# Uneven early/late split of output scaling and storing at the end of the recurrence

A Trainium2 kernel in raw Bass, reviewed for correctness before it was run.

## The reference

~~~python
import numpy as np
import jax
import jax.numpy as jnp
def _softmax(x, axis=-1):
    return jax.nn.softmax(x, axis=axis)
def _gelu(x):
    return jax.nn.gelu(x, approximate=True)
def _silu(x):
    return jax.nn.silu(x)
def _sigmoid(x):
    return jax.nn.sigmoid(x)
def _layernorm(x, axis=-1, eps=1e-05):
    m = jnp.mean(x, axis=axis, keepdims=True)
    v = jnp.var(x, axis=axis, keepdims=True)
    return (x - m) / jnp.sqrt(v + eps)
def _scatter_add(tgt, idx, src, axis=0):
    return tgt.at[idx].add(src)
def _segment_sum(src, seg, n):
    return jax.ops.segment_sum(src, seg, n)
kernel_name = 'mk_seq_preln_d1_jaxref_r8_a8868f'
def setup_inputs(seed: int=0):
    np.random.seed(seed)
    _w = jnp.asarray
    def _L0_attn_setup():
        import jax, jax.numpy as jnp
        import numpy as np
        B, T, D = (4, 256, 128)
        H, Kd = (4, 32)
        Vd = 64
        KEY_DIM, VAL_DIM = (H * Kd, H * Vd)
        CONV = 4
        EPS = 1e-06
        LN_EPS = 1e-05
        def _layernorm(x, g, b):
            m = jnp.mean(x, -1, keepdims=True)
            v = jnp.mean((x - m) ** 2, -1, keepdims=True)
            return (x - m) * jax.lax.rsqrt(v + LN_EPS) * g + b
        def _rmsnorm(x, w):
            return x * jax.lax.rsqrt(jnp.mean(x * x, -1, keepdims=True) + EPS) * w
        def _l2norm(x):
            return x * jax.lax.rsqrt(jnp.sum(x * x, -1, keepdims=True) + EPS)
        def _causal_conv_silu(x, w):
            t = x.shape[1]
            xp = jnp.pad(x, ((0, 0), (CONV - 1, 0), (0, 0)))
            y = xp[:, 0:t, :] * w[:, 0]
            for i in range(1, CONV):
                y = y + xp[:, i:i + t, :] * w[:, i]
            return jax.nn.silu(y)
        def _gated_delta_rule(q, k, v, g, beta):
            qT = jnp.moveaxis(q, 1, 0)
            kT = jnp.moveaxis(k, 1, 0)
            vT = jnp.moveaxis(v, 1, 0)
            gT = jnp.moveaxis(g, 1, 0)
            bT = jnp.moveaxis(beta, 1, 0)
            S0 = jnp.zeros((q.shape[0], H, Kd, Vd), q.dtype)
            def step(S, inp):
                q_t, k_t, v_t, g_t, b_t = inp
                S = S * jnp.exp(g_t)[..., None, None]
                kv = jnp.einsum('bhk,bhkv->bhv', k_t, S)
                delta = (v_t - kv) * b_t[..., None]
                S = S + k_t[..., :, None] * delta[..., None, :]
                o = jnp.einsum('bhk,bhkv->bhv', q_t, S)
                return (S, o)
            _, o = jax.lax.scan(step, S0, (qT, kT, vT, gT, bT))
            return jnp.moveaxis(o, 0, 1)
        def _forward(x, ln1_g, ln1_b, ln2_g, ln2_b, rms_in_w, Wq, Wk, Wv, conv_q_w, conv_k_w, conv_v_w, Wa, dt_bias, A_log, Wb, Wg, o_norm_w, Wo, W2, b2):
            b, t, _ = x.shape
            h = _layernorm(x, ln1_g, ln1_b)
            h = _rmsnorm(h, rms_in_w)
            q = _causal_conv_silu(h @ Wq, conv_q_w).reshape(b, t, H, Kd)
            k = _causal_conv_silu(h @ Wk, conv_k_w).reshape(b, t, H, Kd)
            v = _causal_conv_silu(h @ Wv, conv_v_w).reshape(b, t, H, Vd)
            q = _l2norm(q) * Kd ** (-0.5)
            k = _l2norm(k)
            g = -jnp.exp(A_log) * jax.nn.softplus(h @ Wa + dt_bias)
            beta = jax.nn.sigmoid(h @ Wb)
            o = _gated_delta_rule(q, k, v, g, beta)
            gate = (h @ Wg).reshape(b, t, H, Vd)
            o = _rmsnorm(o, o_norm_w) * jax.nn.silu(gate)
            enc = o.reshape(b, t, VAL_DIM) @ Wo
            x = x + enc
            h2 = _layernorm(x, ln2_g, ln2_b)
            x_out = jax.nn.gelu(h2 @ W2 + b2, approximate=False) + x
            return x_out
        key = jax.random.key(seed)
        ks = jax.random.split(key, 16)
        r = lambda k, shp, s=0.02: jax.random.normal(k, shp, dtype=jnp.float32) * s
        return {'x': jax.random.normal(ks[0], (B, T, D), dtype=jnp.float32), 'ln1_g': jnp.ones((D,), jnp.float32), 'ln1_b': jnp.zeros((D,), jnp.float32), 'ln2_g': jnp.ones((D,), jnp.float32), 'ln2_b': jnp.zeros((D,), jnp.float32), 'rms_in_w': jnp.ones((D,), jnp.float32), 'Wq': r(ks[1], (D, KEY_DIM)), 'Wk': r(ks[2], (D, KEY_DIM)), 'Wv': r(ks[3], (D, VAL_DIM)), 'conv_q_w': r(ks[4], (KEY_DIM, CONV), 0.3), 'conv_k_w': r(ks[5], (KEY_DIM, CONV), 0.3), 'conv_v_w': r(ks[6], (VAL_DIM, CONV), 0.3), 'Wa': r(ks[7], (D, H)), 'dt_bias': r(ks[8], (H,), 0.5), 'A_log': jnp.log(jax.random.uniform(ks[9], (H,), minval=1.0, maxval=16.0)), 'Wb': r(ks[10], (D, H)), 'Wg': r(ks[11], (D, VAL_DIM)), 'o_norm_w': jnp.ones((Vd,), jnp.float32), 'Wo': r(ks[12], (VAL_DIM, D)), 'W2': r(ks[13], (D, D)), 'b2': jnp.zeros((D,), jnp.float32)}
    _L0_attn_in = _L0_attn_setup()
    def _L0_ffn_setup():
        import jax, jax.numpy as jnp
        import numpy as np
        BLOCK = 16
        _GRID = jnp.array([0.0, 0.5, 1.0, 1.5, 2.0, 3.0, 4.0, 6.0], dtype=jnp.float32)
        _MID = jnp.array([0.25, 0.75, 1.25, 1.75, 2.5, 3.5, 5.0], dtype=jnp.float32)
        def fp4_quant_dequant(x):
            shape = x.shape
            xb = x.reshape(shape[:-1] + (shape[-1] // BLOCK, BLOCK))
            scale = jnp.max(jnp.abs(xb), axis=-1, keepdims=True) / 6.0
            scale = jnp.maximum(scale, jnp.float32(1e-12))
            xn = xb / scale
            idx = jnp.searchsorted(_MID, jnp.abs(xn))
            q = _GRID[idx] * jnp.sign(xn) * scale
            return q.reshape(shape)
        def fp4_linear(x, w):
            xq = fp4_quant_dequant(x)
            wq = fp4_quant_dequant(w)
            return jnp.einsum('bsk,nk->bsn', xq, wq)
        key = jax.random.key(seed)
        k1, k2, k3, k4 = jax.random.split(key, 4)
        H, I = (128, 352)
        x = jax.random.normal(k1, (4, 512, H), dtype=jnp.float32)
        w_gate = jax.random.normal(k2, (I, H), dtype=jnp.float32) * 0.02
        w_up = jax.random.normal(k3, (I, H), dtype=jnp.float32) * 0.02
        w_down = jax.random.normal(k4, (H, I), dtype=jnp.float32) * 0.02
        return {'x': x, 'w_gate': w_gate, 'w_up': w_up, 'w_down': w_down}
    _L0_ffn_in = _L0_ffn_setup()
    _d = {'L0_attn_x': _L0_attn_in['x'], 'L0_attn_ln1_g': _L0_attn_in['ln1_g'], 'L0_attn_ln1_b': _L0_attn_in['ln1_b'], 'L0_attn_ln2_g': _L0_attn_in['ln2_g'], 'L0_attn_ln2_b': _L0_attn_in['ln2_b'], 'L0_attn_rms_in_w': _L0_attn_in['rms_in_w'], 'L0_attn_Wq': _L0_attn_in['Wq'], 'L0_attn_Wk': _L0_attn_in['Wk'], 'L0_attn_Wv': _L0_attn_in['Wv'], 'L0_attn_conv_q_w': _L0_attn_in['conv_q_w'], 'L0_attn_conv_k_w': _L0_attn_in['conv_k_w'], 'L0_attn_conv_v_w': _L0_attn_in['conv_v_w'], 'L0_attn_Wa': _L0_attn_in['Wa'], 'L0_attn_dt_bias': _L0_attn_in['dt_bias'], 'L0_attn_A_log': _L0_attn_in['A_log'], 'L0_attn_Wb': _L0_attn_in['Wb'], 'L0_attn_Wg': _L0_attn_in['Wg'], 'L0_attn_o_norm_w': _L0_attn_in['o_norm_w'], 'L0_attn_Wo': _L0_attn_in['Wo'], 'L0_attn_W2': _L0_attn_in['W2'], 'L0_attn_b2': _L0_attn_in['b2'], 'L0_ffn_w_gate': _L0_ffn_in['w_gate'], 'L0_ffn_w_up': _L0_ffn_in['w_up'], 'L0_ffn_w_down': _L0_ffn_in['w_down']}
    _x0 = _d['L0_attn_x']
    _d['L0_attn_x'] = jax.random.normal(jax.random.fold_in(jax.random.key(seed), 1), (8, 256, 128), dtype=_x0.dtype)
    del _x0
    return _d
def reference(L0_attn_x, L0_attn_ln1_g, L0_attn_ln1_b, L0_attn_ln2_g, L0_attn_ln2_b, L0_attn_rms_in_w, L0_attn_Wq, L0_attn_Wk, L0_attn_Wv, L0_attn_conv_q_w, L0_attn_conv_k_w, L0_attn_conv_v_w, L0_attn_Wa, L0_attn_dt_bias, L0_attn_A_log, L0_attn_Wb, L0_attn_Wg, L0_attn_o_norm_w, L0_attn_Wo, L0_attn_W2, L0_attn_b2, L0_ffn_w_gate, L0_ffn_w_up, L0_ffn_w_down):
    def _L0_attn_ref(x, ln1_g, ln1_b, ln2_g, ln2_b, rms_in_w, Wq, Wk, Wv, conv_q_w, conv_k_w, conv_v_w, Wa, dt_bias, A_log, Wb, Wg, o_norm_w, Wo, W2, b2):
        import jax, jax.numpy as jnp
        import numpy as np
        B, T, D = (4, 256, 128)
        H, Kd = (4, 32)
        Vd = 64
        KEY_DIM, VAL_DIM = (H * Kd, H * Vd)
        CONV = 4
        EPS = 1e-06
        LN_EPS = 1e-05
        def _layernorm(x, g, b):
            m = jnp.mean(x, -1, keepdims=True)
            v = jnp.mean((x - m) ** 2, -1, keepdims=True)
            return (x - m) * jax.lax.rsqrt(v + LN_EPS) * g + b
        def _rmsnorm(x, w):
            return x * jax.lax.rsqrt(jnp.mean(x * x, -1, keepdims=True) + EPS) * w
        def _l2norm(x):
            return x * jax.lax.rsqrt(jnp.sum(x * x, -1, keepdims=True) + EPS)
        def _causal_conv_silu(x, w):
            t = x.shape[1]
            xp = jnp.pad(x, ((0, 0), (CONV - 1, 0), (0, 0)))
            y = xp[:, 0:t, :] * w[:, 0]
            for i in range(1, CONV):
                y = y + xp[:, i:i + t, :] * w[:, i]
            return jax.nn.silu(y)
        def _gated_delta_rule(q, k, v, g, beta):
            qT = jnp.moveaxis(q, 1, 0)
            kT = jnp.moveaxis(k, 1, 0)
            vT = jnp.moveaxis(v, 1, 0)
            gT = jnp.moveaxis(g, 1, 0)
            bT = jnp.moveaxis(beta, 1, 0)
            S0 = jnp.zeros((q.shape[0], H, Kd, Vd), q.dtype)
            def step(S, inp):
                q_t, k_t, v_t, g_t, b_t = inp
                S = S * jnp.exp(g_t)[..., None, None]
                kv = jnp.einsum('bhk,bhkv->bhv', k_t, S)
                delta = (v_t - kv) * b_t[..., None]
                S = S + k_t[..., :, None] * delta[..., None, :]
                o = jnp.einsum('bhk,bhkv->bhv', q_t, S)
                return (S, o)
            _, o = jax.lax.scan(step, S0, (qT, kT, vT, gT, bT))
            return jnp.moveaxis(o, 0, 1)
        def _forward(x, ln1_g, ln1_b, ln2_g, ln2_b, rms_in_w, Wq, Wk, Wv, conv_q_w, conv_k_w, conv_v_w, Wa, dt_bias, A_log, Wb, Wg, o_norm_w, Wo, W2, b2):
            b, t, _ = x.shape
            h = _layernorm(x, ln1_g, ln1_b)
            h = _rmsnorm(h, rms_in_w)
            q = _causal_conv_silu(h @ Wq, conv_q_w).reshape(b, t, H, Kd)
            k = _causal_conv_silu(h @ Wk, conv_k_w).reshape(b, t, H, Kd)
            v = _causal_conv_silu(h @ Wv, conv_v_w).reshape(b, t, H, Vd)
            q = _l2norm(q) * Kd ** (-0.5)
            k = _l2norm(k)
            g = -jnp.exp(A_log) * jax.nn.softplus(h @ Wa + dt_bias)
            beta = jax.nn.sigmoid(h @ Wb)
            o = _gated_delta_rule(q, k, v, g, beta)
            gate = (h @ Wg).reshape(b, t, H, Vd)
            o = _rmsnorm(o, o_norm_w) * jax.nn.silu(gate)
            enc = o.reshape(b, t, VAL_DIM) @ Wo
            x = x + enc
            h2 = _layernorm(x, ln2_g, ln2_b)
            x_out = jax.nn.gelu(h2 @ W2 + b2, approximate=False) + x
            return x_out
        return _forward(x, ln1_g, ln1_b, ln2_g, ln2_b, rms_in_w, Wq, Wk, Wv, conv_q_w, conv_k_w, conv_v_w, Wa, dt_bias, A_log, Wb, Wg, o_norm_w, Wo, W2, b2)
    def _L0_ffn_ref(x, w_gate, w_up, w_down):
        import jax, jax.numpy as jnp
        import numpy as np
        BLOCK = 16
        _GRID = jnp.array([0.0, 0.5, 1.0, 1.5, 2.0, 3.0, 4.0, 6.0], dtype=jnp.float32)
        _MID = jnp.array([0.25, 0.75, 1.25, 1.75, 2.5, 3.5, 5.0], dtype=jnp.float32)
        def fp4_quant_dequant(x):
            shape = x.shape
            xb = x.reshape(shape[:-1] + (shape[-1] // BLOCK, BLOCK))
            scale = jnp.max(jnp.abs(xb), axis=-1, keepdims=True) / 6.0
            scale = jnp.maximum(scale, jnp.float32(1e-12))
            xn = xb / scale
            idx = jnp.searchsorted(_MID, jnp.abs(xn))
            q = _GRID[idx] * jnp.sign(xn) * scale
            return q.reshape(shape)
        def fp4_linear(x, w):
            xq = fp4_quant_dequant(x)
            wq = fp4_quant_dequant(w)
            return jnp.einsum('bsk,nk->bsn', xq, wq)
        gate = fp4_linear(x, w_gate)
        y = fp4_linear(x, w_up)
        h = jax.nn.silu(gate) * y
        return fp4_linear(h, w_down)
    x = L0_attn_x
    x = x + _L0_attn_ref(_layernorm(x, axis=-1), L0_attn_ln1_g, L0_attn_ln1_b, L0_attn_ln2_g, L0_attn_ln2_b, L0_attn_rms_in_w, L0_attn_Wq, L0_attn_Wk, L0_attn_Wv, L0_attn_conv_q_w, L0_attn_conv_k_w, L0_attn_conv_v_w, L0_attn_Wa, L0_attn_dt_bias, L0_attn_A_log, L0_attn_Wb, L0_attn_Wg, L0_attn_o_norm_w, L0_attn_Wo, L0_attn_W2, L0_attn_b2)
    x = x + _L0_ffn_ref(_layernorm(x, axis=-1), L0_ffn_w_gate, L0_ffn_w_up, L0_ffn_w_down)
    return x
_drawn_inputs = setup_inputs
def setup_inputs(seed=0):
    import zlib
    import numpy as np
    out = dict(_drawn_inputs(seed))
    spreads = {'L0_attn_ln1_g': (1.0, 0.6),
     'L0_attn_ln1_b': (0.0, 0.8),
     'L0_attn_ln2_g': (1.0, 0.6),
     'L0_attn_ln2_b': (0.0, 0.8),
     'L0_attn_rms_in_w': (1.0, 0.6),
     'L0_attn_o_norm_w': (1.0, 0.6),
     'L0_attn_b2': (0.0, 0.296)}
    factors = {'L0_attn_Wq': 4.449,
     'L0_attn_Wk': 4.414,
     'L0_attn_Wv': 4.387,
     'L0_attn_conv_q_w': 4.466,
     'L0_attn_conv_k_w': 4.3,
     'L0_attn_conv_v_w': 4.248,
     'L0_attn_Wa': 8.0,
     'L0_attn_dt_bias': 8.0,
     'L0_attn_A_log': 8.0,
     'L0_attn_Wb': 8.0,
     'L0_attn_Wg': 4.415,
     'L0_attn_Wo': 4.375,
     'L0_ffn_w_gate': 8.0,
     'L0_ffn_w_up': 8.0,
     'L0_ffn_w_down': 8.0}
    for name, (base, spread) in spreads.items():
        noise = np.random.default_rng([zlib.crc32(name.encode()), seed]).standard_normal(out[name].shape)
        drawn = base * np.exp(spread * noise) if base else spread * noise
        out[name] = jnp.asarray(drawn.astype(out[name].dtype))
    for name, factor in factors.items():
        out[name] = (out[name] * factor).astype(out[name].dtype)
    return out
~~~

## The kernel before

This version passed the check below.

Parts that the change does not touch are left out, as marked.

~~~python
from contextlib import ExitStack
import concourse.bass as bass
from concourse import mybir
F32 = mybir.dt.float32
BF16 = mybir.dt.bfloat16
I32 = mybir.dt.int32
U16 = mybir.dt.uint16
ALU = mybir.AluOpType
ACT = mybir.ActivationFunctionType
AX_X = mybir.AxisListType.X
P = 128
NB, T, D = 8, 256, 128
H, KD, VD = 4, 32, 64
CONV = 4
C = 32
NC = T // C
TPB = T // P
NT = NB * TPB
NG = NB * NC
HV = H * VD
KEY = H * KD
FFN = 352
BLOCK = 16
WARM_UP = 18
WARM_UP_SHORT = 10
LN_EPS = 1e-5
RMS_EPS = 1e-6
# ... lines 28 to 65 left out
RSQRT_STEPS = 11
# ... lines 67 to 104 left out
def project(nc, d, keep):
    with ExitStack() as ctx:
        def sb(name, shape, dt=F32):
            return ctx.enter_context(nc.sbuf_tensor(name, shape, dt))
        def ps(name, shape):
            return ctx.enter_context(nc.psum_tensor(name, shape, F32))
        def sem(name):
            return ctx.enter_context(nc.semaphore(name))
        x_sb, xn, kq, gate = keep["x"], keep["xn"], keep["kq"], keep["gate"]
        ident, wf = keep["ident"], keep["wf"]
        G = 2
        GT = NT // G
# ... lines 117 to 179 left out
        FAC = 2 * GT + 4 + RSQRT_STEPS
        RMS = 1 + RSQRT_STEPS
        CSTEPS = 2 * (CONV - 1)
        GB = GT // TPB
        VAT = 2 * KEY
# ... lines 185 to 321 left out
        def _(v):
            def factors(g, base):
                st = Steps(v, dve, base, FAC)
                part = slice(g * GT, (g + 1) * GT)
                v.wait_ge(x_in[g], 32)
                for k in range(g * GT, (g + 1) * GT):
# ... lines 328 to 331 left out
                st.wait()
                st.did(v.tensor_scalar(v4[:, 0, part], mv[:, part, 1], LN_EPS, None, ALU.add))
                st.did(v.tensor_scalar(v4[:, 1, part], mv[:, part, 1], 1 + LN_EPS, LN_EPS * LN_EPS, ALU.mult, ALU.add))
                st.wait()
                rsqrt(v, st, r4[:, :, part], v4[:, :, part], t4[:, :, part])
                st.wait()
                for k in range(2):
                    st.did(v.scalar_tensor_tensor(m4[:, k, part], mv[:, part, 0], -1.0, r4[:, k, part], ALU.mult, ALU.mult))
                st.end()
            def affines(g):
                row = lambda k: ln1[:, k, :].unsqueeze(1).to_broadcast([P, GT // 2, D])
                for half in range(2):
                    part = slice(g * GT + half * GT // 2, g * GT + (half + 1) * GT // 2)
                    v.wait_ge(h0_ready, g * GT + (half + 1) * GT // 2)
                    v.tensor_tensor(h0[:, part, :], h0[:, part, :], row(0), ALU.mult).then_inc(affine0, 1)
                    v.wait_ge(affine0, 2 * g + half + 1)
                    v.tensor_tensor(h1[:, part, :], h0[:, part, :], row(1), ALU.add).then_inc(affine, 1)
            def rms(g, base):
                st = Steps(v, dve, base, RMS)
                part = slice(g * GT, (g + 1) * GT)
                v.wait_ge(sq_done, (g + 1) * GT)
                st.did(v.tensor_scalar(v2[:, part], ssq[:, part], 1.0 / D, RMS_EPS, ALU.mult, ALU.add))
                st.wait()
                rsqrt(v, st, r2[:, part], v2[:, part], t2[:, part])
                st.end()
            def take_h(n, s, m):
# ... lines 358 to 363 left out
            def square(n, s):
                v.wait_ge(kq_ready, n + 1)
                if after(n, 2):
                    v.wait_ge(row_mm, n - 1)
                part = kq[:, :, bass.ds(n * T, T)]
                v.tensor_tensor(sq[:, s, :].rearrange("p (a t) -> p a t", a=2), part, part, ALU.mult).then_inc(kqsq_ready, 1)
            def convolve(n, s, m, take_next):
                if after(n, 1):
# ... lines 372 to 436 left out
def chunk(nc, d, keep):
    with ExitStack() as ctx:
        def sb(name, shape, dt=F32):
            return ctx.enter_context(nc.sbuf_tensor(name, shape, dt))
        def ps(name, shape):
            return ctx.enter_context(nc.psum_tensor(name, shape, F32))
        def sem(name):
            return ctx.enter_context(nc.semaphore(name))
# ... lines 445 to 516 left out
        v_scaled = sem("v_scaled")
        def part(k):
            return raw[:, :, k * H:(k + 1) * H].rearrange("g i h -> g h i")
        V_SPLIT = 40
        INV = 2 * (C - 1)
        def matrices(eng, k):
            cols = slice(k * 16, (k + 1) * 16)
            return eng.tensor_tensor(m_sb[:, cols, :], m_sb[:, cols, :], ndec[:, cols, :], ALU.mult)
        def scale_v(eng, lo, hi):
# ... lines 526 to 547 left out
        def _(pool):
# ... lines 549 to 573 left out
            for k in range(4):
                pool.wait_ge(decay_ready, k + 1)
                pool.wait_ge(k_taken, 2 * k + 2)
                cols = slice(k * 16, (k + 1) * 16)
                pool.tensor_tensor(qk_decay[:, cols, :], qk_decay[:, cols, :], decay[:, cols, :], ALU.mult).then_inc(qk_ready, 1)
            pool.wait_ge(k_mm, NC)
# ... lines 580 to 585 left out
        def _(act):
            def spread_k(c):
                if c >= 2:
                    act.wait_ge(k_mm, c - 1)
                for h in range(H):
                    rows_ = slice(h * C, (h + 1) * C)
                    last = act.activation(kbd[c % 2][rows_, :, h * C:(h + 1) * C],
                                          kq[rows_, 0, :].rearrange("p (b t) -> p b t", b=NB)[:, :, c * C:(c + 1) * C], ACT.Copy)
# ... lines 594 to 602 left out
            act.activation(nega4[:, :], alog4[:, :], ACT.Exp).then_inc(eb_ready, 1)
            act.activation(eb[:, :, :], part(1), ACT.Exp, scale=-1.0).then_inc(eb_ready, 1)
            act.wait_ge(xa_ready, 1)
            act.activation(u[:, :, :], ax[:, :, :], ACT.Exp, scale=-1.0).then_inc(act_done, 1)
# ... lines 607 to 644 left out
        def _(v):
# ... lines 646 to 652 left out
            v.wait_ge(raw_in, 48)
            st.did(v.tensor_tensor(xa[:, :, :], part(0), bias4[:, :].unsqueeze(2).to_broadcast([NG, H, C]), ALU.add))
            st.wait()
            st.did(v.scalar_tensor_tensor(ax[:, :, :], xa[:, :, :], -1.0, xa[:, :, :], ALU.mult, ALU.max))
            st.wait()
            v.tensor_scalar(n2[:, 0, :].rearrange("g (h i) -> g h i", h=H), part(2), RMS_EPS, None, ALU.add).then_inc(xa_ready, 1)
            st.did(v.tensor_scalar(n2[:, 1, :].rearrange("g (h i) -> g h i", h=H), part(3), RMS_EPS, None, ALU.add))
            v.wait_ge(xa_ready, 1)
            st.wait()
# ... lines 662 to 717 left out
            for k in range(4):
# ... lines 719 to 721 left out
                v.wait_ge(decay_ready, k + 1)
                cols = slice(k * 16, (k + 1) * 16)
                v.scalar_tensor_tensor(ndec[:, cols, :], decay[:, cols, :], -1.0,
                                       scal[:, 1, cols].unsqueeze(2).to_broadcast([P, 16, C]), ALU.mult, ALU.mult).then_inc(ndec_ready, 1)
                v.wait_ge(ndec_ready, k + 1)
                if k < 2:
                    v.wait_ge(k_taken, 2 * k + 2)
                    matrices(v, k).then_inc(m_ready, 1)
            st.did(v.tensor_tensor(tail_c[:, :], decay[:, :, C - 1], scal[:, 1, :], ALU.mult))
            v.wait_ge(v_in, 16 * H)
            scale_v(v, V_SPLIT, NG).then_inc(v_scaled, 1)
            v.wait_ge(lp_in[0], 16 * H)
            invert(v, Steps(v, inv_own, 0, INV), lp[0], tp[0], tmp)
def invert(eng, st, lp, tp, tmp):
    for j in range(C - 1):
        n, m = j + 1, C - 1 - j
        prod = tmp[:, 0:n * m].rearrange("p (c i) -> p c i", c=n)
        st.did(eng.tensor_tensor(prod, tp[:, 0:n, j:j + 1].to_broadcast([P, n, m]),
                                 lp[:, j:j + 1, j + 1:].to_broadcast([P, n, m]), ALU.mult))
        st.wait()
        st.did(eng.tensor_tensor(tp[:, 0:n, j + 1:], tp[:, 0:n, j + 1:], prod, ALU.add))
        st.wait()
def recur(nc, d, keep):
    with ExitStack() as ctx:
        def sb(name, shape, dt=F32):
            return ctx.enter_context(nc.sbuf_tensor(name, shape, dt))
        def ps(name, shape):
            return ctx.enter_context(nc.psum_tensor(name, shape, F32))
        def sem(name):
            return ctx.enter_context(nc.semaphore(name))
        wf, w_q = keep["wf"], keep["w_q"]
        kq, ident, qk_decay, v_sc, scal, lp, tail_c, o_sb = (
            keep[k] for k in ("kq", "ident", "qk_decay", "v_sc", "scal", "lp", "tail_c", "o"))
        HB = NB // 2
        HW = HB * VD
        tp, kbd, qbd, abd, tbd = (keep[k] for k in ("tp", "kbd", "qbd", "abd", "tbd"))
        tmp = sb("inv_tmp1", [P, C * C // 4])
        ktok = [sb(f"ktok{i}", [P, NB, P]) for i in range(2)]
        state = sb("state", [P, NB, VD])
        faded = sb("faded", [P, NB, VD])
        gks = sb("gks", [P, NB, VD])
        r_sb = sb("r_sb", [P, NB, VD])
        w_sb = sb("w_sb", [P, NB, VD])
        wt_sb = sb("wt_sb", [P, NB, VD])
        osq = sb("osq", [P, 2, NB, VD])
        ss = sb("ss", [P, NG])
        f1 = sb("f1", [P, NG])
        f2 = sb("f2", [P, NG])
        f3 = sb("f3", [P, NG])
        f4 = sb("f4", [P, NG])
        ps_c = [ps(f"ps_c{i}", [P, HB, VD * 2]) for i in range(2)]
        ps_o = [ps(f"ps_o{i}", [P, NB, VD]) for i in range(2)]
        ps_kt = [ps(f"ps_kt{i}", [P, HB, P]) for i in range(2)]
        inv_own = sem("inv_pool")
        t_stored = [sem(f"t_stored{i}") for i in range(2)]
        t_in = [sem(f"t_in{i}") for i in range(2)]
        kbd_ready = sem("kbd_ready3")
        qbd_ready = sem("qbd_ready")
        abd_ready = sem("abd_ready")
        kt_mm = sem("kt_mm")
        ktok_ready = sem("ktok_ready")
        ks_mm = sem("ks_mm")
        r_ready = sem("r_ready")
        z_mm = sem("z_mm")
        w_ready = sem("w_ready")
        grow_mm = sem("grow_mm")
        state_ready = sem("state_ready")
        qs_mm = sem("qs_mm")
        aw_mm = sem("aw_mm")
        o_ready = sem("o_ready")
        osq_ready = sem("osq_ready")
        summed = sem("summed")
        own = sem("dve_steps3")
        factors_ready = sem("factors_ready")
        f_steps = sem("f_steps")
        own_w = sem("own_w")
        wq_ready = sem("wq_ready")
        o_scaled = [sem("o_scaled_dve"), sem("o_scaled_pool")]
        o_stored = sem("o_stored")
        INV = 2 * (C - 1)
        block = ctx.enter_context(nc.Block())
        def halves(t, half):
            return t[:, half * HB:(half + 1) * HB, :]
        SPLIT = 3
        FACTORS = 3 + RSQRT_STEPS
        WB = 3 * WCH * P // BLOCK
        room = o_sb[:, :, :, :].rearrange("p c b v -> p (c b v)")
        n = WB * BLOCK
        w_bufs = {"x": wf[:, :, :].rearrange("p c k -> p (c k)"), "amax": sb("w_amax", [P, WB])[:, :],
                  "scale": sb("w_scale", [P, WB])[:, :], "inv": sb("w_inv", [P, WB])[:, :],
                  "xs": room[:, 0:n], "big": room[:, n:2 * n], "r": room[:, 2 * n:3 * n],
                  "pw": room[:, 3 * n:3 * n + n // 2].bitcast(U16)}
        def scale_outputs(eng, c):
            return eng.tensor_tensor(o_sb[:, c, :, :], o_sb[:, c, :, :],
                                     f4[:, c * NB:(c + 1) * NB].unsqueeze(2).to_broadcast([P, NB, VD]), ALU.mult)
        @block.sync
        def _(sp):
            def load_t(c, s):
                if c >= 2:
                    sp.wait_ge(z_mm, 2 * c - 2)
                for h in range(H):
                    rows_ = slice(h * C, (h + 1) * C)
                    sp.dma_start(tbd[s][rows_, :, rows_],
                                 d["t_scratch"].rearrange("u (h c b) k i -> u c h k b i", h=H, b=NB)[c // (NC // 2), c % (NC // 2), h]).then_inc(t_in[s], 16)
            for u in range(2):
                if u:
                    sp.wait_ge(inv_own, INV)
                sp.dma_start(d["t_scratch"][u], tp[u][:, :, :]).then_inc(t_stored[u], 16)
                sp.wait_ge(t_stored[u], 16)
                for c in range(u * NC // 2, (u + 1) * NC // 2):
                    load_t(c, c % 2)
            for u in range(2):
                if u:
                    sp.wait_ge(o_scaled[0], SPLIT)
                sp.wait_ge(o_scaled[1], NC // 2 + u * (NC // 2 - SPLIT))
                for h in range(H):
                    sp.dma_start(d["o_scratch"].rearrange("(u g i) (h v) -> u h i g v", u=2, i=C, h=H)[u, h],
                                 o_sb[h * C:(h + 1) * C, u * NC // 2:(u + 1) * NC // 2, :, :].rearrange("p c b v -> p (c b) v")).then_inc(o_stored, 16)
            sp.wait_ge(o_stored, 16 * 2 * H)
        @block.gpsimd
        def _(pool):
            invert(pool, Steps(pool, inv_own, 0, INV), lp[1], tp[1], tmp)
            pool.wait_ge(factors_ready, 1)
            for c in range(NC // 2):
                scale_outputs(pool, c).then_inc(o_scaled[1], 1)
            pool.wait_ge(factors_ready, 2)
            pool.wait_ge(o_ready, NC)
            for c in range(NC // 2 + SPLIT, NC):
                scale_outputs(pool, c).then_inc(o_scaled[1], 1)
        @block.scalar
        def _(act):
            def spread(c, s):
                if not isinstance(c, int) or c >= 2:
                    act.wait_ge(aw_mm, c - 1)
                for k, dst, done in ((0, kbd, kbd_ready), (1, qbd, qbd_ready)):
                    for h in range(H):
                        rows_ = slice(h * C, (h + 1) * C)
                        last = act.activation(dst[s][rows_, :, rows_],
                                              kq[rows_, k, :].rearrange("p (b t) -> p b t", b=NB)[:, :, bass.ds(c * C, C)], ACT.Copy)
                    last.then_inc(done, 1)
                for h in range(H):
                    rows_ = slice(h * C, (h + 1) * C)
                    last = act.activation(abd[s][rows_, :, rows_], qk_decay[rows_, bass.ds(c * NB, NB), :], ACT.Copy)
                last.then_inc(abd_ready, 1)
            def take_ktok(c, s):
                act.wait_ge(kt_mm, c + 1)
                if not isinstance(c, int) or c >= 2:
                    act.wait_ge(grow_mm, 2 * c - 2)
                for half in range(2):
                    last = act.activation(halves(ktok[s], half), ps_kt[half][:, :, :], ACT.Copy)
                last.then_inc(ktok_ready, 1)
            def square(c, s):
                act.wait_ge(o_ready, c + 1)
                act.activation(osq[:, s, :, :], o_sb[:, bass.ds(c, 1), :, :].rearrange("p c b v -> p (c b) v"), ACT.Square).then_inc(osq_ready, 1)
            spread(0, 0)
            take_ktok(0, 0)
            spread(1, 1)
            take_ktok(1, 1)
            with act.Fori(0, NC // 2 - 2) as i:
                spread(i * 2 + 2, 0)
                take_ktok(i * 2 + 2, 0)
                square(i * 2, 0)
                spread(i * 2 + 3, 1)
                take_ktok(i * 2 + 3, 1)
                square(i * 2 + 1, 1)
            spread(NC - 2, 0)
            take_ktok(NC - 2, 0)
            square(NC - 4, 0)
            spread(NC - 1, 1)
            for c in range(NC - 3, NC):
                square(c, c % 2)
        @block.tensor
        def _(pe):
            mm = nc.tensor.matmul
            def turn(c, s):
                pe.wait_ge(kbd_ready, c + 1)
                if not (isinstance(c, int) and c == 0):
                    pe.wait_ge(ktok_ready, c)
                for b in range(NB):
                    last = nc.tensor.transpose(ps_kt[b // HB][:, b % HB, :], kbd[s][:, b, :], ident[:, :])
                last.then_inc(kt_mm, 1)
            def product(c, half, lhsT, rhs):
                for b in range(half * HB, (half + 1) * HB):
                    last = mm(ps_c[half][:, b % HB, 0:VD], lhsT[:, b, :], rhs(b), start=True, stop=True)
                return last
            def step(c, s, m, turn_next):
                first_chunk = isinstance(c, int) and c == 0
                last_chunk = isinstance(c, int) and c == NC - 1
                if not first_chunk:
                    for half in range(2):
                        pe.wait_ge(state_ready, 2 * c + half - 1)
                        if half == 0:
                            pe.wait_ge(kbd_ready, c + 1)
                        product(c, half, kbd[s], lambda b: state[:, b, :]).then_inc(ks_mm, 1)
                    pe.wait_ge(qbd_ready, c + 1)
                    if after(c, 2):
                        pe.wait_ge(o_ready, c - 1)
                    for b in range(NB):
                        mm(ps_o[s][:, b, :], qbd[s][:, b, :], state[:, b, :], start=(b == 0), stop=False)
                pe.wait_ge(t_in[s], 16 * H * m + 16 * H)
                for half in range(2):
                    if first_chunk:
                        product(c, half, tbd[s], lambda b: v_sc[:, b * NC, :]).then_inc(z_mm, 1)
                    else:
                        pe.wait_ge(r_ready, 2 * c + half - 1)
                        product(c, half, tbd[s], lambda b: r_sb[:, b, :]).then_inc(z_mm, 1)
                if turn_next:
                    turn_next()
                if not last_chunk:
                    pe.wait_ge(ktok_ready, c + 1)
                for half in range(2):
                    pe.wait_ge(w_ready, 2 * c + half + 1)
                    if not last_chunk:
                        product(c, half, ktok[s], lambda b: wt_sb[:, b, :]).then_inc(grow_mm, 1)
                pe.wait_ge(abd_ready, c + 1)
                for b in range(NB):
                    last = mm(ps_o[s][:, b, :], abd[s][:, b, :], w_sb[:, b, :], start=(first_chunk and b == 0), stop=(b == NB - 1))
                last.then_inc(aw_mm, 1)
            turn(0, 0)
            warm_up(nc, ps_o[1][:, :, :].rearrange("p b v -> p (b v)"), ident, WARM_UP)
            step(0, 0, 0, lambda: turn(1, 1))
            step(1, 1, 0, lambda: turn(2, 0))
            with pe.Fori(0, NC // 2 - 2) as i:
                step(i * 2 + 2, 0, i + 1, lambda: turn(i * 2 + 3, 1))
                step(i * 2 + 3, 1, i + 1, lambda: turn(i * 2 + 4, 0))
            step(NC - 2, 0, NC // 2 - 1, None)
            step(NC - 1, 1, NC // 2 - 1, None)
        @block.vector
        def _(v):
            PER = 2 * 2
            def copy_outputs(c, s):
                v.wait_ge(aw_mm, c + 1)
                v.tensor_copy(o_sb[:, bass.ds(c, 1), :, :].rearrange("p c b v -> p (c b) v"), ps_o[s][:, :, :]).then_inc(o_ready, 1)
            def sum_squares(c, s):
                v.wait_ge(osq_ready, c + 1)
                v.tensor_reduce(ss[:, bass.ds(c * NB, NB)], osq[:, s, :, :], AX_X, ALU.add).then_inc(summed, 1)
            def step(c, s):
                first_chunk = isinstance(c, int) and c == 0
                last_chunk = isinstance(c, int) and c == NC - 1
                base = c * PER - PER
                bc = lambda q, half: scal[:, q, bass.ds(c * NB + half * HB, HB)].unsqueeze(2).to_broadcast([P, HB, VD])
                if not first_chunk:
                    for half in range(2):
                        v.wait_ge(ks_mm, 2 * c + half - 1)
                        v.tensor_tensor(halves(gks, half), ps_c[half][:, :, 0:VD], bc(3, half), ALU.mult).then_inc(own, 1)
                    for half in range(2):
                        v.wait_ge(own, base + half + 1)
                        vs = v_sc[:, :, :].rearrange("p (b c) v -> p b (c v)", b=NB)[:, half * HB:(half + 1) * HB, bass.ds(c * VD, VD)]
                        v.tensor_tensor(halves(r_sb, half), vs, halves(gks, half), ALU.subtract).then_inc(r_ready, 1)
                    if not last_chunk:
                        for half in range(2):
                            v.tensor_tensor(halves(faded, half), halves(state, half), bc(5, half), ALU.mult).then_inc(own, 1)
                for half in range(2):
                    v.wait_ge(z_mm, 2 * c + half + 1)
                    if not last_chunk:
                        v.tensor_tensor(halves(wt_sb, half), ps_c[half][:, :, 0:VD],
                                        tail_c[:, bass.ds(c * NB + half * HB, HB)].unsqueeze(2).to_broadcast([P, HB, VD]), ALU.mult)
                    v.tensor_tensor(halves(w_sb, half), ps_c[half][:, :, 0:VD], bc(1, half), ALU.mult).then_inc(w_ready, 1)
                if after(c, 1):
                    copy_outputs(c - 1, 1 - s)
                if after(c, 2):
                    sum_squares(c - 2, s)
                if not last_chunk:
                    for half in range(2):
                        v.wait_ge(grow_mm, 2 * c + half + 1)
                        if first_chunk:
                            v.tensor_copy(halves(state, half), ps_c[half][:, :, 0:VD]).then_inc(state_ready, 1)
                        else:
                            v.wait_ge(own, base + 3 + half)
                            v.tensor_tensor(halves(state, half), halves(faded, half), ps_c[half][:, :, 0:VD], ALU.add).then_inc(state_ready, 1)
            def factors(u):
                part = slice(u * NG // 2, (u + 1) * NG // 2)
                st = Steps(v, f_steps, u * FACTORS, FACTORS)
                st.did(v.tensor_tensor(f1[:, part], scal[:, 4, part], scal[:, 4, part], ALU.mult))
                v.wait_ge(summed, (u + 1) * NC // 2)
                st.wait()
                st.did(v.scalar_tensor_tensor(f2[:, part], f1[:, part], 1.0 / VD, ss[:, part], ALU.mult, ALU.mult))
                st.wait()
                st.did(v.tensor_scalar(f1[:, part], f2[:, part], RMS_EPS, None, ALU.add))
                st.wait()
                rsqrt(v, st, f3[:, part], f1[:, part], f2[:, part])
                st.wait()
                v.tensor_tensor(f4[:, part], f3[:, part], scal[:, 4, part], ALU.mult).then_inc(factors_ready, 1)
                st.end()
            st = Steps(v, own_w, 0, FP4_STEPS)
            for k in range(FP4_STEPS):
                fp4_step(v, st, k, w_bufs)
            st.wait()
            v.tensor_tensor(w_q[:, :, :].rearrange("p c (g k) -> p (c g) k", k=BLOCK), w_bufs["r"].rearrange("p (g k) -> p g k", k=BLOCK),
                            w_bufs["scale"].unsqueeze(2).to_broadcast([P, WB, BLOCK]), ALU.mult).then_inc(wq_ready, 1)
            st.end()
            v.wait_ge(wq_ready, 1)
            step(0, 0)
            step(1, 1)
            with v.Fori(0, NC // 2 - 2) as i:
                step(i * 2 + 2, 0)
                step(i * 2 + 3, 1)
            step(NC - 2, 0)
            factors(0)
            step(NC - 1, 1)
            copy_outputs(NC - 1, 1)
            sum_squares(NC - 2, 0)
            sum_squares(NC - 1, 1)
            factors(1)
            v.wait_ge(factors_ready, 2)
            v.wait_ge(o_ready, NC)
            for c in range(NC // 2, NC // 2 + SPLIT):
                scale_outputs(v, c).then_inc(o_scaled[0], 1)
def layer_factors(v, st, mv, var, fac, shift, tmp):
    st.did(v.tensor_scalar(var[:, :], mv[:, :, 1], LN_EPS, None, ALU.add))
    st.wait()
    rsqrt(v, st, fac[:, :], var[:, :], tmp[:, :])
    st.wait()
    st.did(v.scalar_tensor_tensor(shift[:, :], mv[:, :, 0], -1.0, fac[:, :], ALU.mult, ALU.mult))
FACTOR_STEPS = RSQRT_STEPS + 2
def attend_out(nc, d, keep):
    with ExitStack() as ctx:
        def sb(name, shape, dt=F32):
            return ctx.enter_context(nc.sbuf_tensor(name, shape, dt))
        def ps(name, shape):
            return ctx.enter_context(nc.psum_tensor(name, shape, F32))
        def sem(name):
            return ctx.enter_context(nc.semaphore(name))
        x_sb, xn, gate, ident, wo, x1, fac, shift = (
            keep[k] for k in ("x", "xn", "gate", "ident", "wo", "x1", "fac", "shift"))
        on = sb("on", [P, NB, TPB, HV])
        og = sb("og", [P, 2, TPB, HV])
        ogT = [sb(f"ogT{i}", [P, TPB, 2, P]) for i in range(2)]
        stats = sb("stats4", [P, NT, 6])
        mv = sb("mv4", [P, NT, 2])
        var = sb("var4", [P, NT])
        tmp = sb("tmp4", [P, NT])
        wgu, wdn = keep["wgu"], keep["wdn"]
        w_q = keep["w_q"]
        ps_wt = [ps(f"ps_wt{i}", [P, WCH * P]) for i in range(3)]
        ps_og = [ps(f"ps_og{i}", [P, TPB, 2, P]) for i in range(2)]
        ps_e = [ps(f"ps_e{i}", [P, TPB, D]) for i in range(2)]
        on_in = [sem(f"on_in{i}") for i in range(NB)]
        gated = sem("gated")
        og_mm = sem("og_mm")
        ogT_ready = sem("ogT_ready")
        enc_mm = sem("enc_mm")
        x1_ready = sem("x1_ready")
        x01_ready = sem("x01_ready")
        own = sem("dve_steps4")
        wt_mm = sem("wt_mm")
        wt_ready = sem("wt_ready")
        block = ctx.enter_context(nc.Block())
        @block.sync
        def _(sp):
            for n in range(NB):
                for t in range(TPB):
                    rows = d["o_scratch"].rearrange("(t c b i) f -> t b c i f", t=TPB, b=NB, i=C)[t, n]
                    sp.dma_start(on[:, n, t, :], rows).then_inc(on_in[n], 16)
        @block.gpsimd
        def _(pool):
            def weigh(n):
                pool.wait_ge(on_in[n], 16 * TPB)
                if n >= 2:
                    pool.wait_ge(og_mm, n - 1)
                pool.tensor_tensor(og[:, n % 2, :, :].rearrange("p t f -> p (t f)"), on[:, n, :, :].rearrange("p t f -> p (t f)"),
                                   gate[:, n * TPB * H:(n + 1) * TPB * H, :].rearrange("p a v -> p (a v)"), ALU.mult).then_inc(gated, 1)
            for n in range(NB):
                weigh(n)
        @block.tensor
        def _(pe):
            def turn(n, s, m):
                pe.wait_ge(gated, n + 1)
                if not isinstance(n, int) or n >= 2:
                    pe.wait_ge(ogT_ready, n - 1)
                for t in range(TPB):
                    for k in range(2):
                        last = nc.tensor.transpose(ps_og[s][:, t, k, :], og[:, s, t, k * P:(k + 1) * P], ident[:, :])
                last.then_inc(og_mm, 1)
            def encode(n, s, m):
                pe.wait_ge(ogT_ready, n + 1)
                if not isinstance(n, int) or n >= 2:
                    pe.wait_ge(x1_ready, n - 1)
                for t in range(TPB):
                    for k in range(2):
                        last = nc.tensor.matmul(ps_e[s][:, t, :], ogT[s][:, t, k, :], wo[:, k, :], start=(k == 0), stop=(k == 1))
                last.then_inc(enc_mm, 1)
            warm_up(nc, ps_wt[0], ident, WARM_UP_SHORT)
            peeled(pe, turn, encode)
            for j in range(3):
                for c in range(WCH):
                    last = nc.tensor.transpose(ps_wt[j][:, c * P:(c + 1) * P], w_q[:, j * WCH + c, :], ident[:, :])
# ... lines 1109 to 1147 left out
def gelu_layer(nc, d, keep):
    with ExitStack() as ctx:
        def sb(name, shape, dt=F32):
            return ctx.enter_context(nc.sbuf_tensor(name, shape, dt))
        def ps(name, shape):
            return ctx.enter_context(nc.psum_tensor(name, shape, F32))
        def sem(name):
            return ctx.enter_context(nc.semaphore(name))
# ... lines 1156 to 1263 left out
def fp4_step(v, st, k, q):
# ... lines 1265 to 1280 left out
    elif k == 6:
        st.did(v.tensor_tensor(q["big"], q["xs"], q["pw"].bitcast(BF16), ALU.add))
    else:
        st.did(v.tensor_tensor(q["r"], q["big"], q["pw"].bitcast(BF16), ALU.subtract))
FP4_STEPS = 8
WCH = 3
def feed_forward(nc, d, keep):
    with ExitStack() as ctx:
        def sb(name, shape, dt=F32):
            return ctx.enter_context(nc.sbuf_tensor(name, shape, dt))
        def ps(name, shape):
            return ctx.enter_context(nc.psum_tensor(name, shape, F32))
        def sem(name):
            return ctx.enter_context(nc.semaphore(name))
        x2, ident, fac2, shift2 = (keep[k] for k in ("x2", "ident", "fac2", "shift2"))
        wgu, wdn = keep["wgu"], keep["wdn"]
        YN, HN = TPB * D, TPB * FFN
# ... lines 1298 to 1303 left out
        N, B, HB = HN + YN, (HN + YN) // BLOCK, HN // BLOCK
# ... lines 1305 to 1336 left out
        FIRST = 8
        PER, LAST = 11, 9
        def base(n):
            return 2 * FIRST + PER * n - (PER - LAST if isinstance(n, int) and n == NB - 1 else 0)
        def through(n):
            return base(n) + (LAST if isinstance(n, int) and n >= NB - 2 else PER)
        def scaled_at(n):
            return base(n) + (4 if isinstance(n, int) and n >= NB - 2 else 5)
        block = ctx.enter_context(nc.Block())
        @block.sync
# ... lines 1347 to 1486 left out
        def _(v):
            def rounding(st, s, h, y_of):
                lo, hi = (0 if h is not None else HB), (B if y_of is not None else HB)
                part = slice(lo * BLOCK, hi * BLOCK)
                by = lambda a: a.rearrange("p (g k) -> p g k", k=BLOCK)
                if h is None and y_of:
# ... lines 1493 to 1502 left out
                if h is not None:
                    v.wait_ge(yq_ready, h + 1 if y_of is not None else NB)
                    if after(h, 2):
                        v.wait_ge(hq_ready, h * TPB - TPB)
# ... lines 1507 to 1522 left out
                st.wait()
                st.did(v.tensor_scalar(pw[:, part], xs[:, part].bitcast(U16)[:, 1::2], 0x7F80, None, ALU.bitwise_and))
                st.wait()
                st.did(v.tensor_scalar(pw[:, part], pw[:, part], 0x3F80, 0x0B40, ALU.max, ALU.add))
                st.wait()
                st.did(v.tensor_tensor(big[:, part], xs[:, part], pw[:, part].bitcast(BF16), ALU.add))
                st.wait()
                st.did(v.tensor_tensor(r[:, s, part], big[:, part], pw[:, part].bitcast(BF16), ALU.subtract))
                st.end()
            def output(n):
# ... lines 1533 to 1535 left out
            def step(n, s, m, more):
                rounding(Steps(v, steps, base(n), PER if more else LAST), s, n, n + 2 if more else None)
            for n in range(2):
                rounding(Steps(v, steps, n * FIRST, FIRST), n, None, n)
# ... lines 1540 to 1542 left out
INPUTS = {
# ... lines 1544 to 1552 left out
def program(nc, d):
    with ExitStack() as ctx:
        def sb(name, shape, dt=F32):
            return ctx.enter_context(nc.sbuf_tensor(name, shape, dt))
# ... lines 1557 to 1570 left out
        with ExitStack() as inner:
            def sb1(name, shape, dt=F32):
                return inner.enter_context(nc.sbuf_tensor(name, shape, dt))
# ... lines 1574 to 1584 left out
            }
            keep["o"] = sb1("o_sb", [P, NC, NB, VD])
            chunk(nc, d, keep)
            recur(nc, d, keep)
# ... lines 1589 to 1597 left out
SCRATCH = {"v_scratch": (NB * T, HV), "row_scratch": (NB * T, 4 * H), "m_scratch": (2, P, NC // 2 * NB * C),
           "t_scratch": (2, P, C, C), "o_scratch": (NB * T, HV)}
def kernel(**inputs):
    import numpy as np
# ... lines 1602 to 1605 left out
    for name, (source, layout) in INPUTS.items():
        a = np.asarray(inputs[source])
        arrays[name] = np.ascontiguousarray(a.T if layout == "T" else a)
        d[name] = nc.dram_tensor(name, arrays[name].shape, mybir.dt.from_np(arrays[name].dtype), kind="ExternalInput").ap()
    for name, shape in SCRATCH.items():
        d[name] = nc.dram_tensor(name, shape, F32, kind="Internal").ap()
    d["out"] = nc.dram_tensor("out", (NB, T, D), F32, kind="ExternalOutput").ap()
# ... lines 1613 to 1615 left out
~~~

## The change

At the end of `recur`, each chunk's output is scaled by its norm factor and stored to `o_scratch`, in two groups. The change moves the group boundary from half of the chunks to `EARLY = NC - 3`, so that five chunks are scaled by GpSimd and stored while the last step still runs. The late group is then three chunks: the Vector engine scales two and GpSimd one, which shortens the tail. The factor columns, semaphore counts and store slices are all rewritten in terms of `EARLY` and the new `SPLIT = 2`.

~~~diff
--- before.py
+++ after.py
@@ -801,9 +801,10 @@
         INV = 2 * (C - 1)
         block = ctx.enter_context(nc.Block())
         def halves(t, half):
             return t[:, half * HB:(half + 1) * HB, :]
-        SPLIT = 3
+        EARLY = NC - 3
+        SPLIT = 2
         FACTORS = 3 + RSQRT_STEPS
         WB = 3 * WCH * P // BLOCK
         room = o_sb[:, :, :, :].rearrange("p c b v -> p (c b v)")
         n = WB * BLOCK
@@ -829,25 +830,27 @@
                 sp.dma_start(d["t_scratch"][u], tp[u][:, :, :]).then_inc(t_stored[u], 16)
                 sp.wait_ge(t_stored[u], 16)
                 for c in range(u * NC // 2, (u + 1) * NC // 2):
                     load_t(c, c % 2)
-            for u in range(2):
-                if u:
+            for c0, c1 in ((0, EARLY), (EARLY, NC)):
+                if c1 == NC:
                     sp.wait_ge(o_scaled[0], SPLIT)
-                sp.wait_ge(o_scaled[1], NC // 2 + u * (NC // 2 - SPLIT))
+                    sp.wait_ge(o_scaled[1], NC - SPLIT)
+                else:
+                    sp.wait_ge(o_scaled[1], EARLY)
                 for h in range(H):
-                    sp.dma_start(d["o_scratch"].rearrange("(u g i) (h v) -> u h i g v", u=2, i=C, h=H)[u, h],
-                                 o_sb[h * C:(h + 1) * C, u * NC // 2:(u + 1) * NC // 2, :, :].rearrange("p c b v -> p (c b) v")).then_inc(o_stored, 16)
+                    sp.dma_start(d["o_scratch"].rearrange("(g i) (h v) -> h i g v", i=C, h=H)[h, :, c0 * NB:c1 * NB, :],
+                                 o_sb[h * C:(h + 1) * C, c0:c1, :, :].rearrange("p c b v -> p (c b) v")).then_inc(o_stored, 16)
             sp.wait_ge(o_stored, 16 * 2 * H)
         @block.gpsimd
         def _(pool):
             invert(pool, Steps(pool, inv_own, 0, INV), lp[1], tp[1], tmp)
             pool.wait_ge(factors_ready, 1)
-            for c in range(NC // 2):
+            for c in range(EARLY):
                 scale_outputs(pool, c).then_inc(o_scaled[1], 1)
             pool.wait_ge(factors_ready, 2)
             pool.wait_ge(o_ready, NC)
-            for c in range(NC // 2 + SPLIT, NC):
+            for c in range(EARLY + SPLIT, NC):
                 scale_outputs(pool, c).then_inc(o_scaled[1], 1)
         @block.scalar
         def _(act):
             def spread(c, s):
@@ -989,12 +992,12 @@
                         else:
                             v.wait_ge(own, base + 3 + half)
                             v.tensor_tensor(halves(state, half), halves(faded, half), ps_c[half][:, :, 0:VD], ALU.add).then_inc(state_ready, 1)
             def factors(u):
-                part = slice(u * NG // 2, (u + 1) * NG // 2)
+                part = slice(EARLY * NB, NG) if u else slice(0, EARLY * NB)
                 st = Steps(v, f_steps, u * FACTORS, FACTORS)
                 st.did(v.tensor_tensor(f1[:, part], scal[:, 4, part], scal[:, 4, part], ALU.mult))
-                v.wait_ge(summed, (u + 1) * NC // 2)
+                v.wait_ge(summed, NC if u else EARLY)
                 st.wait()
                 st.did(v.scalar_tensor_tensor(f2[:, part], f1[:, part], 1.0 / VD, ss[:, part], ALU.mult, ALU.mult))
                 st.wait()
                 st.did(v.tensor_scalar(f1[:, part], f2[:, part], RMS_EPS, None, ALU.add))
@@ -1024,9 +1027,9 @@
             sum_squares(NC - 1, 1)
             factors(1)
             v.wait_ge(factors_ready, 2)
             v.wait_ge(o_ready, NC)
-            for c in range(NC // 2, NC // 2 + SPLIT):
+            for c in range(EARLY, EARLY + SPLIT):
                 scale_outputs(v, c).then_inc(o_scaled[0], 1)
 def layer_factors(v, st, mv, var, fac, shift, tmp):
     st.did(v.tensor_scalar(var[:, :], mv[:, :, 1], LN_EPS, None, ALU.add))
     st.wait()
~~~

## The check

The check is the build for the chip, then a run in the instruction-level simulator with its race detector on. The run must end, and the outputs must be finite and agree with the reference within bounds. The ways it can end:

A. it passes
B. a data race: two accesses to the same memory (SBUF, PSUM or DRAM) that nothing orders, a PSUM bank conflict among them
C. a semaphore race: a wait that different increments can meet, or an increment or clear that is not ordered with a wait and can change what the wait sees
D. deadlock or hang: instructions wait on each other for ever, whether the build finds the cycle, the simulator stops, or the run times out
E. NaN or inf turns up in an output or on the way
F. wrong values: finite, but they differ from the reference by more than the check allows
G. a read of memory that was never written or still holds another tile's data, or an access out of bounds
H. the build refuses the kernel: no space, an operand or instruction that the hardware rules do not allow, or a check of the builder such as low-precision accumulation
I. the chip stops the program with an error

## The review, before the run

The constants are NC = 8, NB = 8, NG = 64, C = 32, so EARLY = 5 and SPLIT = 2.

**Early factors.** This place deserves the least trust, because chunk 4 is now in the early group.
- `factors(0)` runs after `step(NC - 2, 0)` and waits `summed >= 5`.
- `sum_squares(c - 2, s)` runs in steps 2 to 6, for chunks 0 to 4, so exactly five increments come earlier in the same queue.
- The fifth needs `osq_ready >= 5`, which comes from `square(NC - 4, 0)`, chunk 4 on ScalarE. That call stands before `spread(NC - 1, 1)`.
- The old program already had `sum_squares(4, 0)` inside step 6, so no new cross-engine wait appears and no cycle can form.

**Late factors.** `summed >= NC` needs chunks 5, 6 and 7. Chunk 5 is summed in step 7, and chunks 6 and 7 by the explicit calls before `factors(1)`. The total is 8.

**Factor columns.** `slice(0, 40)` and `slice(40, 64)` are disjoint and cover NG. `ss` columns 0:40 are chunks 0 to 4, which matches the wait. GpSimd reads `f4[:, 0:40]` while Vector later writes columns 40:64, so there is no overlap. The step count stays at FACTORS for each call, so the `f_steps` bases hold.

**o_sb, chunk 4.**
- Vector writes it in `copy_outputs(4, 0)` and raises `o_ready` to 5.
- ScalarE waits on that in `square` and raises `osq_ready`.
- Vector waits on that in `sum_squares`, then raises `factors_ready`.
- GpSimd waits on `factors_ready` before the in-place scale.

Both the write and the ScalarE read are therefore ordered before GpSimd's access. This is the chain that chunks 0 to 3 already used.

**o_sb, late chunks.**
- Vector scales `range(5, 7)` and GpSimd `range(7, 8)`. With the early `range(5)`, every chunk is scaled exactly once.
- Both engines wait `factors_ready >= 2` and `o_ready >= NC`. `factors(1)` follows `osq_ready >= 8`, so all the squares have been read.
- `copy_outputs` for chunks 6 and 7 can run beside the early scaling and store, but it touches other columns.
- The FP4 scratch in `room` is finished before `step(0, 0)`, through `wq_ready`, as before.

**Store waits.**
- The early store waits `o_scaled[1] >= 5`, which is GpSimd's first five increments.
- The late store waits `o_scaled[0] >= 2`, Vector's two, and `o_scaled[1] >= NC - SPLIT = 6`, GpSimd's 5 + 1.
- Each semaphore has one producing engine, so no other increment can satisfy a wait early.
- There are still eight stores. Each adds 16 to `o_stored`, so `16 * 2 * H = 128` is exact, and it is waited on only at the full total.

**Store shapes.**
- `"(g i) (h v) -> h i g v"` on (2048, 256) gives h = 4, i = 32, g = 64, v = 64.
- The slice `[h, :, c0 * NB:c1 * NB, :]` is [32, 40, 64] and then [32, 24, 64].
- The SBUF side, `o_sb[32 rows, c0:c1]` as `p (c b) v`, has the same shapes, and its c and b dims merge (strides 512 and 64).
- The old `(u g i)` form put chunk c, batch b at g = c * 8 + b, as this one does. `attend_out` reads `(t c b i)`, which is the same order.
- The DMA page of the Trainium skill says the slowest dims decide how many engines share a transfer. Here 32 rows give 16 engines, with about 80 runs of 256 bytes each, far below its 65,535 limit.

**Other uses.** `SPLIT` appears nowhere else in `recur`, and `V_SPLIT` in `chunk` is a separate name. The buffers, PSUM banks and matmul flags are unchanged. Arithmetic per element is the same, so the numerics do not move.

**Deadlock.** Of the other engines, GpSimd waits only on Vector's factor and output signals. Vector never waits on GpSimd in this block. SP's second wait depends only on work that follows from those two.

Chances: A 94%, B 2%, C 1%, D 1%, E 0.3%, F 0.7%, G 0.3%, H 0.6%, I 0.1%.
Forecast: A.

## The result

The version passed the check.

## Which parts matter

Each of these was run through the same check:

- the change without its part at lines 833 to 839 (from `for u in range(2):`) of the kernel before: passed the check
- the change without its part at lines 993 to 996 (from `part = slice(u * NG // 2, (u + 1) * NG // 2)`) of the kernel before: read memory that it had not written, or went out of bounds ("RuntimeError: Attempt to read data for sbuf tensor f4 (id: 110) accessed memory that's potentially conflicting with /   - ndec (line 440, ")

## Why

The new boundary is `EARLY = NC - 3`. With NC = 8 and NB = 8 it is 5, so chunk 4 moves from the late group to the early one. The change holds because the factor slice and the scaling ranges on chunk 4's path moved together; the stores, as shown below, could have stayed on the old boundary.

**Factor columns.** This is the riskiest place, and a run decides it. GpSimd waits `factors_ready >= 1` and then scales `range(EARLY)`, reading `f4[:, c * NB:(c + 1) * NB]`, which is columns 0 to 39 in all. `factors(0)` now writes `slice(0, EARLY * NB)`, the same 40 columns. The run without that part kept `slice(u * NG // 2, (u + 1) * NG // 2)`, which is columns 0 to 31 for the first call. It stopped with "Attempt to read data for sbuf tensor f4 (id: 110) accessed memory that's potentially conflicting with", followed by `ndec`. By the counts above, chunk 4 reads columns 32 to 39, which only the second call would have written. The bytes there still belonged to an earlier tensor. The message as printed gives neither the engine nor the columns, so those are read from the code.

**The sums behind the factors.** `factors(0)` waits `summed >= EARLY`. Steps 2 to 6 call `sum_squares(c - 2, s)` for chunks 0 to 4. That is five increments, all earlier on Vector's queue than `factors(0)`, which follows `step(NC - 2, 0)`. The fifth needs `square(NC - 4, 0)` on ScalarE, and `sum_squares` already waited for that square in the old program. If the slice had moved and the wait had stayed at 4, the wait on `summed` would no longer cover the reduce that writes chunk 4's `ss` columns, and the order would rest on the `f_steps` wait that stands in `factors(0)` before `ss` is read (not run).

**In-place scaling of chunk 4.** The chain has four links:
- `copy_outputs` raises `o_ready`.
- `square` reads the chunk and raises `osq_ready`.
- `sum_squares` waits for that and raises `summed`.
- `factors(0)` waits for that and raises `factors_ready`, on which GpSimd waits.

So the write and the ScalarE read both come before the scale.

**Late group.** Vector scales `range(EARLY, EARLY + SPLIT)`, chunks 5 and 6. GpSimd scales `range(EARLY + SPLIT, NC)`, chunk 7. Each chunk is scaled once. Both engines wait for `factors_ready >= 2` and `o_ready >= NC`.

**Stores.** The first group waits for GpSimd's five increments. The second waits for Vector's two and for `NC - SPLIT` = 6 from GpSimd. The stores are still eight, so `o_stored` still reaches 128. The run that kept the old store loop passed as well, and the numbers show why. Its first wait is 4, which covers chunks 0 to 3. Its second is 4 + (4 - 2) = 6, which equals `NC - SPLIT`. The new store bounds are therefore not needed for right results; they change when the stores start, with chunk 4 now in the early group. Keeping the first wait at 4 with the new slice would have let chunk 4 be stored while GpSimd was still scaling it (not run).

**Queue order on SP.** All `load_t` calls stand before the store waits, so no step waits for a load behind a store.

The evidence does not show whether the tail became shorter.

## On a chip

The gain in time is open: the SBUF page of the Trainium skill says that a Vector instruction with two SBUF inputs contends with a GpSimd instruction that reads SBUF, and more GpSimd scaling now stands beside Vector's last step. No chip run is shown.

## The review in hindsight

The forecast was right. The step that decided it is the one under "Factor columns": `slice(0, 40)` and `slice(40, 64)` were set against the chunks GpSimd reads, together with the count of five `summed` increments before `factors(0)`. The run without the `factors` part failed at exactly the tensor those lines are about, so calling the early factors the place of least trust was well aimed.

The review does not mention that the store part could be left out: the old first wait of 4 covers chunks 0 to 3, and 4 + (4 - 2) and `NC - SPLIT` are the same number. This does not touch the verdict.

One small gap: the deadlock paragraph says what GpSimd and SP's second wait depend on, but does not say that all `load_t` calls precede the store waits on SP's queue, nor that Vector depends on GpSimd's `invert` through those loads and the matmuls; `invert` stands before GpSimd's waits on Vector. That order keeps the new, larger early wait from holding back a load that the last step needs.

## What to carry to other kernels

When a change moves the boundary between two groups of work, list every place that encodes it: the producer's column slice, its wait, the consumer's loop range, the store's slice and the store's wait. Compare them in the same unit. A consumer range that grows past the producer's slice can read memory not yet written, as the run without the `factors` part showed. A store that stays on the old boundary can still be right if its waits cover what it stores, so work out each wait's number before calling it stale.
